# First score quadrant: seeding the second PSUM bank from ScalarE and accumulating the A12 product onto it, with the key-bias evacuation moved from VectorE to ScalarE

A Trainium2 kernel in raw Bass, reviewed for correctness before it was run.

## The reference

~~~python
import numpy as np
import jax
import jax.numpy as jnp
def _softmax(x, axis=-1):
    return jax.nn.softmax(x, axis=axis)
def _gelu(x):
    return jax.nn.gelu(x, approximate=True)
def _silu(x):
    return jax.nn.silu(x)
def _sigmoid(x):
    return jax.nn.sigmoid(x)
def _layernorm(x, axis=-1, eps=1e-5):
    m = jnp.mean(x, axis=axis, keepdims=True)
    v = jnp.var(x, axis=axis, keepdims=True)
    return (x - m) / jnp.sqrt(v + eps)
def _scatter_add(tgt, idx, src, axis=0):
    return tgt.at[idx].add(src)
def _segment_sum(src, seg, n):
    return jax.ops.segment_sum(src, seg, n)
kernel_name = 'mk_conv_seq_d1_conv_nchw512_abba49'
def setup_inputs(seed: int = 0):
    np.random.seed(seed)
    _w = jnp.asarray
    def _rec_inputs():
        import jax
        import jax.numpy as jnp
        _gk = jax.random.key(seed)
        x = 7.22e-05 + 1 * jax.random.normal(jax.random.fold_in(_gk, 1), (16, 512, 32, 32), jnp.float32)
        return x
    x = _rec_inputs()
    def _L0_conv_setup():
        import jax, jax.numpy as jnp
        import numpy as np
        import math
        B, C, H, W = (16, 512, 32, 32)
        GROUPS = 32
        EPS = 1e-05
        def group_norm(x, w, b):
            Bx, Cx, Hx, Wx = x.shape
            xg = x.reshape(Bx, GROUPS, Cx // GROUPS, Hx, Wx)
            mean = xg.mean(axis=(2, 3, 4), keepdims=True)
            var = xg.var(axis=(2, 3, 4), keepdims=True)
            xg = (xg - mean) * jax.lax.rsqrt(var + EPS)
            xn = xg.reshape(Bx, Cx, Hx, Wx)
            return xn * w[None, :, None, None] + b[None, :, None, None]
        key = jax.random.key(seed)
        ks = jax.random.split(key, 4)
        x = jax.random.normal(ks[0], (B, C, H, W), dtype=jnp.float32)
        gn_w = jnp.ones((C,), dtype=jnp.float32)
        gn_b = jnp.zeros((C,), dtype=jnp.float32)
        qkv_w = jax.random.normal(ks[1], (3 * C, C), dtype=jnp.float32) * (1.0 / math.sqrt(C))
        qkv_b = jnp.zeros((3 * C,), dtype=jnp.float32)
        out_w = jax.random.normal(ks[2], (C, C), dtype=jnp.float32) * (1.0 / math.sqrt(C))
        out_b = jnp.zeros((C,), dtype=jnp.float32)
        return {'x': x, 'gn_w': gn_w, 'gn_b': gn_b, 'qkv_w': qkv_w, 'qkv_b': qkv_b, 'out_w': out_w, 'out_b': out_b}
    _L0_conv_all = _L0_conv_setup()
    _L0_conv_in = {k: v for k, v in _L0_conv_all.items() if k in ('gn_w', 'gn_b', 'qkv_w', 'qkv_b', 'out_w', 'out_b', )}
    del _L0_conv_all
    return {
        "x": x,
        "L0_conv_gn_w": _L0_conv_in["gn_w"],
        "L0_conv_gn_b": _L0_conv_in["gn_b"],
        "L0_conv_qkv_w": _L0_conv_in["qkv_w"],
        "L0_conv_qkv_b": _L0_conv_in["qkv_b"],
        "L0_conv_out_w": _L0_conv_in["out_w"],
        "L0_conv_out_b": _L0_conv_in["out_b"],
    }
def reference(x, L0_conv_gn_w, L0_conv_gn_b, L0_conv_qkv_w, L0_conv_qkv_b, L0_conv_out_w, L0_conv_out_b):
    import jax
    import jax.numpy as jnp
    def _L0_conv_ref(x, gn_w, gn_b, qkv_w, qkv_b, out_w, out_b):
        import jax, jax.numpy as jnp
        import numpy as np
        import math
        B, C, H, W = (16, 512, 32, 32)
        GROUPS = 32
        EPS = 1e-05
        def group_norm(x, w, b):
            Bx, Cx, Hx, Wx = x.shape
            xg = x.reshape(Bx, GROUPS, Cx // GROUPS, Hx, Wx)
            mean = xg.mean(axis=(2, 3, 4), keepdims=True)
            var = xg.var(axis=(2, 3, 4), keepdims=True)
            xg = (xg - mean) * jax.lax.rsqrt(var + EPS)
            xn = xg.reshape(Bx, Cx, Hx, Wx)
            return xn * w[None, :, None, None] + b[None, :, None, None]
        Bx, Cx, Hx, Wx = x.shape
        N = Hx * Wx
        h = group_norm(x, gn_w, gn_b)
        hf = h.reshape(Bx, Cx, N)
        qkv = jnp.einsum('oc,bcn->bon', qkv_w, hf) + qkv_b[None, :, None]
        q, k, v = jnp.split(qkv, 3, axis=1)
        q = q.transpose(0, 2, 1)
        v = v.transpose(0, 2, 1)
        scale = 1.0 / math.sqrt(Cx)
        attn = jnp.einsum('bnc,bcm->bnm', q, k) * scale
        attn = jax.nn.softmax(attn, axis=-1)
        o = jnp.einsum('bnm,bmc->bnc', attn, v)
        o = o.transpose(0, 2, 1)
        o = jnp.einsum('oc,bcn->bon', out_w, o) + out_b[None, :, None]
        return x + o.reshape(Bx, Cx, Hx, Wx)
    def _gn(v, G=32, eps=1e-5):
        B_, C_, H_, W_ = v.shape
        g = v.reshape(B_, G, C_ // G, H_, W_)
        m = jnp.mean(g, axis=(2, 3, 4), keepdims=True)
        s = jnp.var(g, axis=(2, 3, 4), keepdims=True)
        return ((g - m) / jnp.sqrt(s + eps)).reshape(v.shape)
    def _ln_c(v, eps=1e-6):
        m = jnp.mean(v, axis=1, keepdims=True)
        s = jnp.var(v, axis=1, keepdims=True)
        return (v - m) / jnp.sqrt(s + eps)
    def _ln_t(v, eps=1e-5):
        m = jnp.mean(v, axis=-1, keepdims=True)
        s = jnp.var(v, axis=-1, keepdims=True)
        return (v - m) / jnp.sqrt(s + eps)
    def _to_tokens(v):
        B_, C_, H_, W_ = v.shape
        return v.reshape(B_, C_, H_ * W_).transpose(0, 2, 1)
    def _from_tokens(t, like):
        B_, C_, H_, W_ = like.shape
        return t.transpose(0, 2, 1).reshape(B_, C_, H_, W_)
    x = _L0_conv_ref(x, L0_conv_gn_w, L0_conv_gn_b, L0_conv_qkv_w, L0_conv_qkv_b, L0_conv_out_w, L0_conv_out_b)
    return x
_drawn_inputs = setup_inputs
def setup_inputs(seed=0):
    import zlib
    import numpy as np
    out = dict(_drawn_inputs(seed))
    spreads = {'L0_conv_gn_w': (1.0, 0.6),
     'L0_conv_gn_b': (0.0, 0.1),
     'L0_conv_qkv_b': (0.0, 0.1),
     'L0_conv_out_b': (0.0, 0.1)}
    factors = {}
    for name, (base, spread) in spreads.items():
        noise = np.random.default_rng([zlib.crc32(name.encode()), seed]).standard_normal(out[name].shape)
        drawn = base * np.exp(spread * noise) if base else spread * noise
        out[name] = jnp.asarray(drawn.astype(out[name].dtype))
    for name, factor in factors.items():
        out[name] = (out[name] * factor).astype(out[name].dtype)
    return out
~~~

## The kernel before

This version passed the check below.

Parts that the change does not touch are left out, as marked.

~~~python
from contextlib import ExitStack
import numpy as np
import concourse.bass as bass
from concourse import mybir
FP32 = mybir.dt.float32
FP32R = mybir.dt.float32r
ALU = mybir.AluOpType
ACT = mybir.ActivationFunctionType
AX = mybir.AxisListType
P = 128
B, C, H, W = 16, 512, 32, 32
N = H * W
GROUPS = 32
EPS = 1e-5
SCALE = 1.0 / float(C) ** 0.5
CT = C // P
MT = N // P
HALF = 512
NB = N // HALF
DMA = 16
FIRST_T, T_UNITS, S_UNITS, V_UNITS, REST = 8, 14, 28, 8, 44
def unit(b, stage):
# ... lines 23 to 25 left out
T_ORDER = [(0, 1), (1, 1), (2, 1), (3, 1), (0, 0), (1, 0), (2, 0), (3, 0)]
A22, S1, A11, S2, S3, A12, S4 = range(7)
PRODUCTS = [(A11, "b11"), (A12, "b21"), (S1, "t1"), (S2, "t2"), (S3, "t3"), (A22, "t4"), (S4, "b22")]
P_A11, P_A12, P_S1, P_S2, P_S3, P_A22, P_S4 = range(7)
T_PRODUCTS = [P_A11, P_S1, P_S2, P_A12, P_S3, P_A22, P_S4]
T_BANK = {P_A11: 2, P_S2: 2, P_S3: 2, P_A22: 2, P_A12: 0, P_S1: 4, P_S4: 4}
G_PLACE = {A11: 0, A12: 1, S1: 2, S2: 3, S3: 4}
G_TILE = {A22: 8, S4: 9}
T_SUM = {S1: (1, 4), S2: (2, 5), S3: (3, 6), S4: (7, 8)}
T_SPLIT = {A22: 0, A11: 2, A12: 4, S1: 6, S2: 8, S3: 10, S4: 12}
H_SPLIT = ({"t1": 1, "t3": 2, "t2": 3, "t4": 4}, {"t1": 1, "t2": 2, "t3": 3, "t4": 4})
SPLIT_AT = {A11: (1, 2), A22: (3, 5), A12: (4, 6), S1: (7,), S2: (8,), S3: (9,), S4: (10,)}
# ... lines 38 to 41 left out
BQ, BK, BV, GW, GB, BO = (CT * i for i in range(6))
def attention_kernel(nc, x, wq, wk, wv, wo_t, cols, block_avg, out):
# ... lines 44 to 47 left out
    with ctx:
        def sb(name, shape, dt=FP32):
            return ctx.enter_context(nc.sbuf_tensor(name, shape, dt))
        def sem(name):
            return ctx.enter_context(nc.semaphore(name))
# ... lines 53 to 79 left out
        stats_d = nc.dram_tensor("stats_d", (C, NB * 6), FP32).ap()
        pair_d = nc.dram_tensor("pair_d", (C, 2), FP32).ap()
        sum_row, inv_row = (nc.dram_tensor(n, (NB, HALF), FP32).ap() for n in ("sum_row", "inv_row"))
        bias_row = nc.dram_tensor("bias_row", (1, N), FP32).ap()
        g_dram = nc.dram_tensor("g_dram", (2, P, 2, C), FP32).ap()
        ring = ctx.enter_context(nc.psum_tensor("ring", [P, 8, HALF], FP32))
# ... lines 86 to 120 left out
        def p_tiles(t, nb, m, count=1):
            at = 16 * nb + m
            return t[:, at:at + count, :]
        t_bank = (0, 1, 2, 4, 3, 5, 6, 7)
        g_bank = [3, 0, 1, 2]
        u_bank = [4, 5, 6, 3]
# ... lines 127 to 141 left out
        s_vec, s_vec_sb = sem("weight_vector_done"), sem("weight_vectors_copied")
        s_unit = sem("unit_done")
        s_stats, s_aggr = sem("stats_done"), sem("channel_stats_done")
        s_affine = sem("affine_step")
# ... lines 146 to 152 left out
        s_dot, s_dotall = sem("key_dot_step"), sem("key_dot_all")
        s_bias_out, s_bias_in, s_kb = sem("key_bias_in_dram"), sem("key_bias_spread"), sem("keybias_done")
        s_a21 = sem("a21_copied")
        s_tsum, s_thi, s_tlo = sem("t_part_summed"), sem("t_part_hi_done"), sem("t_part_lo_done")
        s_tp1, s_tu2, s_tu3, s_ta12 = (sem(f"t_{n}_copied") for n in ("first_product", "second_sum", "third_sum", "a12"))
        s_ta11, s_ta22, s_ta21, s_tsums = sem("t_a11_done"), sem("t_a22_done"), sem("t_a21_done"), sem("t_sums_done")
        s_gsum, s_ghi, s_glo = sem("g_block_summed"), sem("g_sum_hi_done"), sem("g_sum_lo_done")
        s_a22_out, s_s4_out, s_gload = sem("g_a22_in_dram"), sem("g_s4_in_dram"), sem("g_blocks_loaded")
        s_vused = sem("first_v_tiles_used")
        s_p1, s_p2, s_p3 = sem("first_product_copied"), sem("second_sum_copied"), sem("third_sum_copied")
        s_c11, s_c12, s_c21, s_c22 = (sem(f"scores{q}_done") for q in ("11", "12", "21", "22"))
        s_vhi, s_vlo = sem("v_hi_done"), sem("v_lo_done")
        s_rmax = [sem(f"max_step{nb}") for nb in range(NB)]
        s_allmax, s_sub, s_exp = sem("max_all"), sem("max_subtracted"), sem("exp_done")
        s_phi, s_plo = sem("p_hi_done"), sem("p_lo_done")
        s_tree, s_allsum = sem("sum_step"), sem("sum_all")
        s_sum_out, s_sum_in = sem("sums_in_dram"), sem("sums_spread")
        s_own, s_inv_out, s_inv = sem("own_sums_inverted"), sem("inverses_in_dram"), sem("inverses_spread")
        s_shifted = sem("input_shifted")
        s_sent = [sem(f"shifted_input_stored{k}") for k in range(CT)]
        s_scaled = sem("output_scaled")
        s_added = [sem(f"output_added{y}") for y in range(4)]
        s_whole, s_last = sem("last_output_whole"), sem("last_output_stored")
        s_carrier = sem("wait_carrier")
        NORM, GSTEP = 8, 8
        def lone_wait(eng, which, count):
            eng.wait_ge(which, count)
            eng.sem_inc(s_carrier, 1)
        block = ctx.enter_context(nc.Block())
        @block.sync
        def _(sp):
            for k in range(CT):
                for side in range(2):
                    sp.dma_start(raw[0][:, 2 * k + side, :], w_v[0][side][:, k, :]).then_inc(s_w[0][k], DMA)
                if k == 0:
                    sp.dma_start(col[:, :], cols).then_inc(s_col, DMA)
            for k in range(CT):
                sp.dma_start(xs[:, k, :], x_v[0, :, k, :]).then_inc(s_x[k], DMA)
            sp.dma_start(avg[:, :], block_avg).then_inc(s_avg, DMA)
            for k in range(CT):
                for side in range(2):
                    sp.dma_start(raw[1][:, 2 * k + side, :], w_v[1][side][:, k, :]).then_inc(s_w[1][k], DMA)
            def key_bias(b):
                sp.wait_ge(s_dotall, b + 1)
                sp.dma_start(bias_row[:, :], h_full[0:1, 1, :]).then_inc(s_bias_out, DMA)
                sp.wait_ge(s_bias_out, (b + 1) * DMA)
                if b > 0:
                    sp.wait_ge(s_kb, b)
                with nc.allow_non_contiguous_dma(reason="1024 numbers"):
                    sp.dma_start(key_raw[:, :], bias_row[0, :].rearrange("(m p) -> p m", p=P)).then_inc(s_bias_in, DMA)
            def group_stats(n):
# ... lines 204 to 207 left out
                if n > 1:
                    sp.wait_ge(s_scaled, (n - 1) * 8)
                else:
                    sp.wait_ge(s_glo, 1)
                sp.dma_start(of_group[:, :], stats_d.rearrange("(g q) e -> g (q e)", g=GROUPS)).then_inc(s_stats_in, DMA)
# ... lines 213 to 221 left out
            def spread_inverses(b, nb):
# ... lines 223 to 225 left out
                if b + nb > 0:
                    sp.wait_ge(s_scaled, b * 8 + nb * CT)
                else:
                    sp.wait_ge(s_glo, 1)
                sp.dma_start(inv[:, :], inv_row[nb:nb + 1, :].to_broadcast([P, HALF])).then_inc(s_inv, DMA)
# ... lines 231 to 262 left out
        def _(pe):
# ... lines 264 to 273 left out
            def product_high(w, k, banks, tiles=range(CT)):
                pe.wait_ge(s_whi[w], k + 1)
                for i in tiles:
                    nc.tensor.matmul(ring[:, banks[i], :], w_hi[w][:, 2 * k, i * P:(i + 1) * P], w_hi[w][:, 2 * k + 1, :],
                                     start=k == 0, stop=False)
            def product_low(w, k, banks, tiles=range(CT)):
                pe.wait_ge(s_wlo[w], k + 1)
                for i in tiles:
                    cs = slice(i * P, (i + 1) * P)
                    nc.tensor.matmul(ring[:, banks[i], :], w_hi[w][:, 2 * k, cs], w_lo[w][:, 2 * k + 1, :],
                                     start=False, stop=False)
                    a = nc.tensor.matmul(ring[:, banks[i], :], w_lo[w][:, 2 * k, cs], w_hi[w][:, 2 * k + 1, :],
                                         start=False, stop=k == CT - 1)
                    if k == CT - 1:
# ... lines 288 to 297 left out
            def zero_products(count):
                for _ in range(count):
                    nc.tensor.matmul(ring[:, 7, :], zeros[:, 0:P], zeros[:, 0:HALF], start=True, stop=True)
            pe.wait_ge(s_zero, 1)
            zero_products(9)
# ... lines 303 to 313 left out
            product_high(1, 0, u_bank, (CT - 1,))
            product_low(1, 0, u_bank, (CT - 1,))
            product_high(1, 1, u_bank, (CT - 1,))
            product_low(1, 1, u_bank)
            for k in (2, 3):
                product_high(1, k, u_bank)
                product_low(1, k, u_bank)
            def t_bank_free(j):
                if j < 3:
                    pe.wait_ge(s_prod_lo[0], CT)
                elif j < 7:
                    pe.wait_ge(s_prod_lo[1], (1, CT, 2, 3)[j - 3])
                else:
                    pe.wait_ge(s_vec_sb, 3)
            def t_bank_read(b, bank):
                if b == 0:
                    j = t_bank.index(bank)
                    if j < 2:
                        pe.wait_ge(s_a21, j + 1)
                    else:
                        pe.wait_ge(s_tsum, (1, 4, 3, 6, 7, 8)[j - 2])
                elif bank < 6:
                    pe.wait_ge((s_ta11, s_ta12, s_ta21)[bank // 2], (b - 1) * 2 + bank % 2 + 1)
                else:
                    pe.wait_ge(s_scaled, (b - 1) * 8 + bank + 1)
            def first_t_units():
                def step(j, k):
                    i, half = T_ORDER[j]
                    here, cs = slice(half * HALF, (half + 1) * HALF), slice(i % 2 * P, (i % 2 + 1) * P)
                    block = k // 2 + 2 * (i // 2)
                    return three(ring[:, t_bank[j], :], g_hi[:, block, k % 2, cs], g_lo[:, block, k % 2, cs],
                                 h_hi[:, k, here], h_lo[:, k, here], k == 0, k == CT - 1)
                t_bank_free(0)
                for k in range(CT):
                    pe.wait_ge(s_hlo, k + 1)
                    for j in range(3):
                        a = step(j, k)
                        if k == CT - 1:
                            a.then_inc(s_unit, 1)
                    if k == 0:
                        first_vectors()
                for j in range(3, 8):
# ... lines 356 to 359 left out
                    for k in range(CT):
                        a = step(j, k)
                    a.then_inc(s_unit, 1)
            def t_products(b):
                for p in T_PRODUCTS:
                    a, name = PRODUCTS[p]
                    opens = p in (P_A11, P_A12, P_S1)
                    if p == P_A11:
                        pe.wait_ge(s_hlo, b * CT + 2)
                    elif p == P_A12:
                        pe.wait_ge(s_hlo, b * CT + 4)
                    elif name[0] == "t":
                        pe.wait_ge(s_hplo, b * 4 + H_SPLIT[1][name])
                    if b == 1 and p == P_S1:
                        pe.wait_ge(s_glo, 4)
                    if p == P_A22:
                        pe.wait_ge(s_gload, (b - 1) * 2 * DMA + 2 * DMA)
                    for o in range(2):
                        if opens:
                            pe.wait_ge(s_scaled, (b - 1) * 8 + T_BANK[p] + o + 1)
                        elif p == P_S2:
                            pe.wait_ge(s_tp1, (b - 1) * 2 + o + 1)
                        elif p == P_S3:
                            pe.wait_ge(s_tu2, (b - 1) * 2 + o + 1)
                        elif p == P_A22:
                            pe.wait_ge(s_tu3, (b - 1) * 2 + o + 1)
                        else:
                            pe.wait_ge(s_ta22, (b - 1) * 2 + o + 1)
                        for kk in range(2):
                            m = three(ring[:, T_BANK[p] + o, :], g_block(g_hi, r_hi, a, kk, o),
                                      g_block(g_lo, r_lo, a, kk, o), moving(h_hi, r_hi, name, kk),
                                      moving(h_lo, r_lo, name, kk), opens and kk == 0, kk == 1, not opens)
                        m.then_inc(s_unit, 1)
            def score_products(b):
                for p, (a, name) in enumerate(PRODUCTS):
                    own_bank = p in (P_A12, P_S1, P_S4)
                    for i in range(CT):
                        cs = slice(i * P, (i + 1) * P)
                        if i == 0:
                            pe.wait_ge(s_tlo, split_done(b, a))
                            if name[0] == "t":
                                pe.wait_ge(s_hplo, b * 4 + H_SPLIT[b > 0][name])
                        if p in (P_A11, P_A12):
                            t_bank_read(b, 4 * own_bank + i)
                        elif p == P_S1:
                            pe.wait_ge(s_c11, b * 4 + i + 1)
                        elif p == P_S2:
                            pe.wait_ge(s_p1, b * 4 + i + 1)
                        elif p == P_S3:
                            pe.wait_ge(s_p2, b * 4 + i + 1)
                        elif p == P_A22:
                            pe.wait_ge(s_p3, b * 4 + i + 1)
                        else:
                            pe.wait_ge(s_c22, b * 4 + i + 1)
                        at = ring[:, 4 * own_bank + i, :]
                        opens = p in (P_A11, P_A12, P_S1)
                        for kk in range(2):
                            m = three(at, t_part(r_hi, a, kk)[:, cs], t_part(r_lo, a, kk)[:, cs],
                                      moving(h_hi, r_hi, name, kk), moving(h_lo, r_lo, name, kk),
                                      opens and kk == 0, kk == 1, not opens)
                        m.then_inc(s_unit, 1)
            def v_units(b):
                for m in range(MT):
                    ms = slice(m * P, (m + 1) * P)
                    if m < CT:
                        pe.wait_ge(s_c21, b * 4 + m + 1)
                    else:
                        pe.wait_ge(s_c12, b * 4 + m - CT + 1)
                    if b == 0 and m == 0:
                        pe.wait_ge(s_prod_lo[1], CT)
                    for k in range(CT):
                        a = three(ring[:, m, :], h_hi[:, k, ms], h_lo[:, k, ms], u_hi[:, k, :], u_lo[:, k, :],
                                  k == 0, k == CT - 1)
                    a.then_inc(s_unit, 1)
            def output_units(b, nb):
                by_keys = (b, nb) != (B - 1, NB - 1)
# ... lines 436 to 438 left out
                for c, m in steps:
# ... lines 440 to 442 left out
                    if c == 0:
                        pe.wait_ge(s_vlo, b * 8 + m + 1)
                        pe.wait_ge(s_plo, b * 8 + nb * CT + m // 2 + 1)
                    a = three(ring[:, CT * nb + c, :], v_part(r_hi, m)[:, cs], v_part(r_lo, m)[:, cs],
                              p_tiles(r_hi, nb, m)[:, 0, :], p_tiles(r_lo, nb, m)[:, 0, :], m == 0, m == MT - 1)
                    if m == MT - 1:
                        a.then_inc(s_unit, 1)
                    if nb == 1 and by_keys and m == 1 and c == CT - 1:
                        a.then_inc(s_vused, 1)
            for b in range(B):
                if b == 0:
                    first_t_units()
                else:
                    t_products(b)
                score_products(b)
# ... lines 458 to 461 left out
        def _(act):
# ... lines 463 to 466 left out
            def product_part(w, i, dst, src):
                act.wait_ge(s_prod[w], i + 1)
                nc.scalar.activation(dst, src, ACT.Identity).then_inc(s_prod_hi[w], 1)
            def h_hi_part(k):
                nc.scalar.activation(h_hi[:, k, :], xs[:, k, :], ACT.Identity, bias=h_bias[:, k:k + 1],
                                     scale=h_scale[:, k:k + 1]).then_inc(s_hhi, 1)
            def h_full_part(k, done):
# ... lines 474 to 500 left out
            for i in range(CT):
                product_part(0, i, g_rows(g_hi, i), ring[:, g_bank[i], :].rearrange("p (a n) -> p a n", a=2))
            weight_part(1, 2)
            act.wait_ge(s_norm, NORM)
# ... lines 505 to 514 left out
            for i in range(CT):
                product_part(1, i, u_hi[:, i, :], ring[:, u_bank[i], :])
            first_full(3)
            for c in range(CT):
                h_combined_part(0, c)
            act.wait_ge(s_vec_sb, 2)
            def first_a21(kk):
                act.wait_ge(s_unit, kk + 1)
                if kk == 0:
                    act.wait_ge(s_dot, CT)
                nc.scalar.activation(stage[:, t_full["a21"] + kk, :], ring[:, t_bank[kk], :], ACT.Identity,
                                     bias=t_bias[:, kk:kk + 1]).then_inc(s_a21, 1)
            def first_direct_part(a, kk):
                j = {A22: 2, A11: 4, A12: 6}[a] + kk
                i = T_ORDER[j][0]
                act.wait_ge(s_unit, j + 1)
                nc.scalar.activation(t_part(r_hi, a, kk), ring[:, t_bank[j], :], ACT.Identity,
                                     bias=t_bias[:, i:i + 1]).then_inc(s_thi, 1)
            def first_sum_part(a, kk):
                act.wait_ge(s_tsum, T_SUM[a][kk])
                nc.scalar.activation(t_part(r_hi, a, kk), stage[:, t_full[a] + kk, :], ACT.Copy).then_inc(s_thi, 1)
            def g_sum_part(a, n, count):
                act.wait_ge(s_gsum, count)
                if a == S1:
                    act.wait_ge(s_unit, unit(0, "S"))
                if a == S2:
                    act.wait_ge(s_a22_out, 2 * DMA)
                nc.scalar.activation(g_place(g_hi, r_hi, a), g_full[a], ACT.Copy).then_inc(s_ghi, 1)
            def copy_t(b, p, kk, to, i, done):
                act.wait_ge(s_unit, unit(b, "T") + 2 * T_PRODUCTS.index(p) + kk + 1)
                if kk == 0:
                    if p == P_A11:
                        act.wait_ge(s_dot, (b + 1) * CT)
                    else:
                        act.wait_ge(s_hplo, b * 4 + (2 if p == P_A22 else 1))
                nc.scalar.activation(stage[:, to + kk, :], ring[:, T_BANK[p] + kk, :], ACT.Identity,
                                     bias=t_bias[:, i:i + 1]).then_inc(done, 1)
            def t_block_part(b, a, kk, ready):
                act.wait_ge(ready, (b - 1) * 2 + kk + 1)
                nc.scalar.activation(t_part(r_hi, a, kk), stage[:, t_at[a] + kk, :], ACT.Copy).then_inc(s_thi, 1)
            def t_sum_part(b, a):
                act.wait_ge(s_tsums, (b - 1) * 4 + (S1, S2, S3, S4).index(a) + 1)
                nc.scalar.activation(t_part(r_hi, a, 0, 2), t_pair(a), ACT.Copy).then_inc(s_thi, 1)
            def copy_first(b, i):
                act.wait_ge(s_bias_out, (b + 1) * DMA)
                act.wait_ge(s_unit, unit(b, "S") + 4 * P_A11 + i + 1)
                nc.scalar.activation(stage[:, i, :], ring[:, i, :], ACT.Identity).then_inc(s_p1, 1)
            def copy_scores(b, p, i, m, to, done):
                act.wait_ge(s_kb, b + 1)
                if b == 0 and p == P_A22:
                    act.wait_ge(s_glo, 4)
                act.wait_ge(s_unit, unit(b, "S") + 4 * p + i + 1)
                nc.scalar.activation(stage[:, to, :], ring[:, i, :], ACT.Identity,
                                     bias=keybias[:, m:m + 1]).then_inc(done, 1)
            def shift_input(b, k):
                if b == 0 and k == 0:
                    act.wait_ge(s_vec_sb, 3)
                nc.scalar.activation(xs[:, k, :], xs[:, k, :], ACT.Identity,
                                     bias=out_bias[:, k:k + 1]).then_inc(s_shifted, 1)
            def group_std_part(n):
                act.wait_ge(s_gstep, (n - 1) * GSTEP + 2)
                nc.scalar.activation(group_std[:, :], group_veps[:, :], ACT.Sqrt).then_inc(s_gstd, 1)
# ... lines 577 to 581 left out
            def p_part(b, nb, q):
                act.wait_ge(s_exp, b * 8 + nb * CT + q + 1)
                if nb == 0 and q == 0:
                    act.wait_ge(s_unit, unit(b, "V"))
                nc.scalar.activation(p_tiles(r_hi, nb, 2 * q, 2), stage[:, 8 * nb + 2 * q:8 * nb + 2 * q + 2, :],
                                     ACT.Copy).then_inc(s_phi, 1)
            def v_hi_part(b, m):
                if b == 0 and m == 0:
                    act.wait_ge(s_s4_out, 2 * DMA)
                act.wait_ge(s_unit, unit(b, "V") + m + 1)
                nc.scalar.activation(v_part(r_hi, m), ring[:, m, :], ACT.Identity).then_inc(s_vhi, 1)
            for b in range(B):
                if b == 0:
# ... lines 595 to 604 left out
                    for i in range(CT):
                        copy_first(b, i)
                else:
                    for kk in range(2):
                        copy_t(b, P_A11, kk, t_at[A11], kk, s_tp1)
                    for kk in range(2):
                        copy_t(b, P_S2, kk, t_at["a21"], kk, s_tu2)
                    for kk in range(2):
                        t_block_part(b, A11, kk, s_ta11)
                    for kk in range(2):
                        copy_t(b, P_S3, kk, t_at[A22], 2 + kk, s_tu3)
                    for kk in range(2):
                        t_block_part(b, A22, kk, s_ta22)
                        copy_t(b, P_A22, kk, t_at[A12], 2 + kk, s_ta12)
                        t_block_part(b, A12, kk, s_ta12)
                    for i, a in enumerate((S1, S2, S3, S4)):
                        t_sum_part(b, a)
                        copy_first(b, i)
                for k in range(CT):
                    shift_input(b, k)
                act.wait_ge(s_tlo, splits(b + 1))
                for i in range(CT):
                    copy_scores(b, P_S2, i, i, 8 + i, s_p2)
                if b == 0:
                    for n, (a, count) in enumerate(((S1, 5), (S2, 6), (S3, 7), (S4, 8))):
                        g_sum_part(a, n, count)
                for i in range(CT):
                    copy_scores(b, P_S3, i, CT + i, 12 + i, s_p3)
                for i in range(CT):
                    copy_scores(b, P_A22, i, CT + i, CT + i, s_c21)
                if b + 1 < B:
                    group_std_part(b + 1)
                exponential(b, 0, 0)
                p_part(b, 0, 0)
                exponential(b, 0, 1)
# ... lines 640 to 659 left out
                if b + 1 < B:
                    act.wait_ge(s_affine, (b + 1) * 3)
                    act.wait_ge(s_unit, unit(b, "A"))
                    for k in range(CT):
                        if k == 0:
# ... lines 665 to 667 left out
                    for c in range(CT):
                        if c == 0:
                            act.wait_ge(s_unit, unit(b, "A") + CT)
                        h_combined_part(b + 1, c)
        @block.gpsimd
        def _(pool):
# ... lines 674 to 676 left out
            def rows(w, k):
                return raw[0][:, 2 * k:2 * k + 2, :] if w == 0 else wo_rows[k][:, :]
            def add_rows(w):
                sides = 2 - w
# ... lines 681 to 720 left out
            def add_output(b, nb, c):
                n = b * 8 + nb * CT + c
                here = slice(nb * HALF, (nb + 1) * HALF)
                if nb == 0:
                    pool.wait_ge(s_sent[c], (b + 1) * DMA)
                pool.wait_ge(s_scaled, n + 1)
                nc.gpsimd.dma_start(out_v[b, :, c, here], scaled[n % 4][:, :],
                                    accum_op=ALU.add).then_inc(s_added[n % 4], DMA)
# ... lines 729 to 747 left out
        def _(dve):
# ... lines 749 to 829 left out
            def key_bias(n):
                if n == 0:
                    dve.wait_ge(s_bqk, 1)
                dve.wait_ge(s_bias_in, (n + 1) * DMA)
                nc.vector.tensor_scalar(keybias[:, :], key_raw[:, :], bqk[:, :], None, ALU.add).then_inc(s_kb, 1)
            def first_full(k):
                dve.wait_ge(s_even[0], DMA)
# ... lines 837 to 876 left out
            def first_sum(a, kk):
                j = {S1: 2, S2: 4, S3: 4, S4: 6}[a] + kk
                i = T_ORDER[j][0]
                if a in (S1, S3):
                    dve.wait_ge(s_a21, kk + 1)
                    other = t_full["a21"]
                else:
                    summand = {S2: S1, S4: S2}[a]
                    dve.wait_ge(s_tsum, T_SUM[summand][kk])
                    other = t_full[summand]
                if kk == 0:
                    if a == S1:
                        dve.wait_ge(s_dot, CT)
                    else:
                        dve.wait_ge(s_hplo, H_SPLIT[0][{S2: "t3", S3: "t1", S4: "t2"}[a]])
                nc.vector.scalar_tensor_tensor(stage[:, t_full[a] + kk, :], ring[:, t_bank[j], :], t_bias[:, i:i + 1],
                                               stage[:, other + kk, :], ALU.add,
                                               ALU.add if a in (S1, S4) else ALU.subtract).then_inc(s_tsum, 1)
            def first_sum_rest(a, kk):
                dve.wait_ge(s_thi, T_SPLIT[a] + kk + 1)
# ... lines 897 to 915 left out
            def t_block(b, p, kk, to, copied, done):
                dve.wait_ge(copied, (b - 1) * 2 + kk + 1)
                dve.wait_ge(s_unit, unit(b, "T") + 2 * T_PRODUCTS.index(p) + kk + 1)
                nc.vector.tensor_tensor(stage[:, to + kk, :], stage[:, to + kk, :], ring[:, T_BANK[p] + kk, :],
                                        ALU.add).then_inc(done, 1)
            def t_block_rest(b, a, kk):
# ... lines 922 to 924 left out
            def t_sums(b):
                at = (b - 1) * 4
                dve.wait_ge(s_ta22, b * 2)
                dve.wait_ge(s_ta21, b * 2)
                dve.wait_ge(s_hplo, (b + 1) * 4)
                nc.vector.tensor_tensor(t_pair(S1), t_pair("a21"), t_pair(A22), ALU.add).then_inc(s_tsums, 1)
                dve.wait_ge(s_tsums, at + 1)
                nc.vector.tensor_tensor(t_pair(S2), t_pair(A11), t_pair(S1), ALU.subtract).then_inc(s_tsums, 1)
                nc.vector.tensor_tensor(t_pair(S3), t_pair(A11), t_pair("a21"), ALU.subtract).then_inc(s_tsums, 1)
                dve.wait_ge(s_tsums, at + 2)
                dve.wait_ge(s_tlo, splits(b) + 6)
                nc.vector.tensor_tensor(t_pair(S4), t_pair(A12), t_pair(S2), ALU.add).then_inc(s_tsums, 1)
            def t_sum_rest(b, a):
                dve.wait_ge(s_thi, splits(b) + SPLIT_AT[a][0])
                nc.vector.tensor_tensor(t_part(r_lo, a, 0, 2), t_pair(a), t_part(r_hi, a, 0, 2).bitcast(FP32),
                                        ALU.subtract).then_inc(s_tlo, 1)
            def add_first(b, i):
                if i == 0:
                    dve.wait_ge(s_kb, b + 1)
                dve.wait_ge(s_p1, b * 4 + i + 1)
                dve.wait_ge(s_unit, unit(b, "S") + 4 * P_A12 + i + 1)
                nc.vector.scalar_tensor_tensor(stage[:, i, :], ring[:, CT + i, :], keybias[:, i:i + 1], stage[:, i, :],
                                               ALU.add, ALU.add).then_inc(s_c11, 1)
            def add_scores(b, p, i, to, copied, done):
                dve.wait_ge(copied, b * 4 + i + 1)
                dve.wait_ge(s_unit, unit(b, "S") + 4 * p + i + 1)
                nc.vector.tensor_tensor(stage[:, to, :], stage[:, to, :], ring[:, CT + i, :], ALU.add).then_inc(done, 1)
            def max_step(b, nb, step, m, ready, count):
                dve.wait_ge(ready, count)
                first = stage[:, (0, 12)[nb], :]
                if step == 1 and b > 0:
                    dve.wait_ge(s_added[nb], b * 2 * DMA)
                if step > 1:
                    dve.wait_ge(s_rmax[nb], b * 7 + step - 1)
                    first = run_max[nb][:, :]
                nc.vector.tensor_tensor(run_max[nb][:, :], first, stage[:, 8 * nb + m, :], ALU.max).then_inc(s_rmax[nb], 1)
            def subtract_max(b, nb, q):
                if q == 0:
# ... lines 963 to 970 left out
            def v_rest(b, m):
                dve.wait_ge(s_vhi, b * 8 + m + 1)
                nc.vector.tensor_tensor(v_part(r_lo, m), ring[:, m, :], v_part(r_hi, m).bitcast(FP32),
                                        ALU.subtract).then_inc(s_vlo, 1)
            def sum_tree(b, nb):
# ... lines 976 to 989 left out
            def scale_output(b, nb, c):
                n = b * 8 + nb * CT + c
                dve.wait_ge(s_inv, (b * 2 + nb + 1) * DMA)
                dve.wait_ge(s_unit, unit(b, "A") + nb * CT + c + 1)
                if b == B - 1 and nb == 1:
                    dve.wait_ge(s_whole, c + 1)
                elif n >= 4:
                    dve.wait_ge(s_added[n % 4], n // 4 * DMA)
                nc.vector.tensor_tensor(scaled[n % 4][:, :], ring[:, CT * nb + c, :], inv[:, :],
                                        ALU.mult).then_inc(s_scaled, 1)
            def whole_output(nb, c):
                n = (B - 1) * 8 + nb * CT + c
                here = slice(nb * HALF, (nb + 1) * HALF)
                dve.wait_ge(s_shifted, B * CT)
                dve.wait_ge(s_scaled, n + 1)
                nc.vector.tensor_tensor(xs[:, c, here], xs[:, c, here], scaled[n % 4][:, :],
                                        ALU.add).then_inc(s_whole, 1)
# ... lines 1007 to 1038 left out
            for b in range(B):
                more = b + 1 < B
                if b == 0:
# ... lines 1042 to 1048 left out
                    for kk in range(2):
                        first_direct_rest(A11, kk)
                    for kk in range(2):
                        for a in (S1, S2, S3):
                            first_sum(a, kk)
                    for kk in range(2):
                        first_direct_rest(A12, kk)
                    h_combined_rest(0, 1)
                    for kk in range(2):
                        first_sum(S4, kk)
                    for a in (S1, S2):
                        for kk in range(2):
                            first_sum_rest(a, kk)
                    key_bias(b)
                    for i in range(CT):
                        add_first(b, i)
                        if i > 0:
                            max_step(b, 0, i, i, s_c11, b * 4 + i + 1)
                    for kk in range(2):
                        first_sum_rest(S3, kk)
                    h_combined_rest(0, 3)
                    for kk in range(2):
                        first_sum_rest(S4, kk)
                    g_sums()
                else:
                    for kk in range(2):
                        t_block(b, P_A12, kk, t_at[A11], s_tp1, s_ta11)
                    for kk in range(2):
                        t_block_rest(b, A11, kk)
                    for kk in range(2):
                        t_block(b, P_S1, kk, t_at[A22], s_tu3, s_ta22)
                    for kk in range(2):
                        t_block_rest(b, A22, kk)
                        t_block_rest(b, A12, kk)
                    for kk in range(2):
                        t_block(b, P_S4, kk, t_at["a21"], s_tu2, s_ta21)
                    t_sums(b)
                    t_sum_rest(b, S1)
                    key_bias(b)
                    add_first(b, 0)
                    t_sum_rest(b, S2)
                    for i in range(1, CT):
                        add_first(b, i)
                        max_step(b, 0, i, i, s_c11, b * 4 + i + 1)
                    t_sum_rest(b, S3)
                    t_sum_rest(b, S4)
                if more:
                    for q in range(CT * NB):
                        stats_part(b + 1, q)
                if b == 0:
                    for n, a in enumerate((S1, S2, S3, S4)):
                        g_sum_rest(a, n)
                for i in range(CT):
                    add_scores(b, P_S1, i, 12 + i, s_p3, s_c22)
                    if i > 0:
                        max_step(b, 1, i, CT + i, s_c22, b * 4 + i + 1)
                for i in range(CT):
                    max_step(b, 0, CT + i, CT + i, s_c21, b * 4 + i + 1)
# ... lines 1107 to 1154 left out
def kernel(x, L0_conv_gn_w, L0_conv_gn_b, L0_conv_qkv_w, L0_conv_qkv_b, L0_conv_out_w, L0_conv_out_b):
# ... lines 1156 to 1169 left out
    ins = [nc.dram_tensor(n, a.shape, mybir.dt.from_np(a.dtype), kind="ExternalInput").ap() for n, a in arrays.items()]
    out = nc.dram_tensor("out", (B, C, N), FP32, kind="ExternalOutput").ap()
# ... lines 1172 to 1175 left out
~~~

## The change

The top-left score block is the sum of the A11 and A12 products plus a per-key bias. Instead of copying A11 to SBUF and having VectorE add the second bank to it, ScalarE now copies A11 from bank `i` into bank `CT + i`. TensorE then accumulates A12 on top of that copy, and ScalarE evacuates the finished sum with the key bias through `copy_scores`. This removes four VectorE additions per image, and the shared helper `t_bank_free_at` lets ScalarE wait for the target bank just as TensorE did.

~~~diff
--- before.py
+++ after.py
@@ -177,8 +177,15 @@
         NORM, GSTEP = 8, 8
         def lone_wait(eng, which, count):
             eng.wait_ge(which, count)
             eng.sem_inc(s_carrier, 1)
+        def t_bank_free_at(b, bank):
+            if b == 0:
+                j = t_bank.index(bank)
+                return (s_a21, j + 1) if j < 2 else (s_tsum, (1, 4, 3, 6, 7, 8)[j - 2])
+            if bank < 6:
+                return (s_ta11, s_ta12, s_ta21)[bank // 2], (b - 1) * 2 + bank % 2 + 1
+            return s_scaled, (b - 1) * 8 + bank + 1
         block = ctx.enter_context(nc.Block())
         @block.sync
         def _(sp):
             for k in range(CT):
@@ -325,18 +332,9 @@
                     pe.wait_ge(s_prod_lo[1], (1, CT, 2, 3)[j - 3])
                 else:
                     pe.wait_ge(s_vec_sb, 3)
             def t_bank_read(b, bank):
-                if b == 0:
-                    j = t_bank.index(bank)
-                    if j < 2:
-                        pe.wait_ge(s_a21, j + 1)
-                    else:
-                        pe.wait_ge(s_tsum, (1, 4, 3, 6, 7, 8)[j - 2])
-                elif bank < 6:
-                    pe.wait_ge((s_ta11, s_ta12, s_ta21)[bank // 2], (b - 1) * 2 + bank % 2 + 1)
-                else:
-                    pe.wait_ge(s_scaled, (b - 1) * 8 + bank + 1)
+                pe.wait_ge(*t_bank_free_at(b, bank))
             def first_t_units():
                 def step(j, k):
                     i, half = T_ORDER[j]
                     here, cs = slice(half * HALF, (half + 1) * HALF), slice(i % 2 * P, (i % 2 + 1) * P)
@@ -398,10 +396,12 @@
                         if i == 0:
                             pe.wait_ge(s_tlo, split_done(b, a))
                             if name[0] == "t":
                                 pe.wait_ge(s_hplo, b * 4 + H_SPLIT[b > 0][name])
-                        if p in (P_A11, P_A12):
-                            t_bank_read(b, 4 * own_bank + i)
+                        if p == P_A11:
+                            t_bank_read(b, i)
+                        elif p == P_A12:
+                            pe.wait_ge(s_p1, b * 4 + i + 1)
                         elif p == P_S1:
                             pe.wait_ge(s_c11, b * 4 + i + 1)
                         elif p == P_S2:
                             pe.wait_ge(s_p1, b * 4 + i + 1)
@@ -411,9 +411,9 @@
                             pe.wait_ge(s_p3, b * 4 + i + 1)
                         else:
                             pe.wait_ge(s_c22, b * 4 + i + 1)
                         at = ring[:, 4 * own_bank + i, :]
-                        opens = p in (P_A11, P_A12, P_S1)
+                        opens = p in (P_A11, P_S1)
                         for kk in range(2):
                             m = three(at, t_part(r_hi, a, kk)[:, cs], t_part(r_lo, a, kk)[:, cs],
                                       moving(h_hi, r_hi, name, kk), moving(h_lo, r_lo, name, kk),
                                       opens and kk == 0, kk == 1, not opens)
@@ -555,11 +555,11 @@
             def t_sum_part(b, a):
                 act.wait_ge(s_tsums, (b - 1) * 4 + (S1, S2, S3, S4).index(a) + 1)
                 nc.scalar.activation(t_part(r_hi, a, 0, 2), t_pair(a), ACT.Copy).then_inc(s_thi, 1)
             def copy_first(b, i):
-                act.wait_ge(s_bias_out, (b + 1) * DMA)
+                act.wait_ge(*t_bank_free_at(b, CT + i))
                 act.wait_ge(s_unit, unit(b, "S") + 4 * P_A11 + i + 1)
-                nc.scalar.activation(stage[:, i, :], ring[:, i, :], ACT.Identity).then_inc(s_p1, 1)
+                nc.scalar.activation(ring[:, CT + i, :], ring[:, i, :], ACT.Identity).then_inc(s_p1, 1)
             def copy_scores(b, p, i, m, to, done):
                 act.wait_ge(s_kb, b + 1)
                 if b == 0 and p == P_A22:
                     act.wait_ge(s_glo, 4)
@@ -620,8 +620,11 @@
                     for i, a in enumerate((S1, S2, S3, S4)):
                         t_sum_part(b, a)
                         copy_first(b, i)
                 for k in range(CT):
+                    if k == 0:
+                        act.wait_ge(s_bias_out, (b + 1) * DMA)
+                    copy_scores(b, P_A12, CT + k, k, k, s_c11)
                     shift_input(b, k)
                 act.wait_ge(s_tlo, splits(b + 1))
                 for i in range(CT):
                     copy_scores(b, P_S2, i, i, 8 + i, s_p2)
@@ -937,15 +940,8 @@
             def t_sum_rest(b, a):
                 dve.wait_ge(s_thi, splits(b) + SPLIT_AT[a][0])
                 nc.vector.tensor_tensor(t_part(r_lo, a, 0, 2), t_pair(a), t_part(r_hi, a, 0, 2).bitcast(FP32),
                                         ALU.subtract).then_inc(s_tlo, 1)
-            def add_first(b, i):
-                if i == 0:
-                    dve.wait_ge(s_kb, b + 1)
-                dve.wait_ge(s_p1, b * 4 + i + 1)
-                dve.wait_ge(s_unit, unit(b, "S") + 4 * P_A12 + i + 1)
-                nc.vector.scalar_tensor_tensor(stage[:, i, :], ring[:, CT + i, :], keybias[:, i:i + 1], stage[:, i, :],
-                                               ALU.add, ALU.add).then_inc(s_c11, 1)
             def add_scores(b, p, i, to, copied, done):
                 dve.wait_ge(copied, b * 4 + i + 1)
                 dve.wait_ge(s_unit, unit(b, "S") + 4 * p + i + 1)
                 nc.vector.tensor_tensor(stage[:, to, :], stage[:, to, :], ring[:, CT + i, :], ALU.add).then_inc(done, 1)
@@ -1060,9 +1056,8 @@
                         for kk in range(2):
                             first_sum_rest(a, kk)
                     key_bias(b)
                     for i in range(CT):
-                        add_first(b, i)
                         if i > 0:
                             max_step(b, 0, i, i, s_c11, b * 4 + i + 1)
                     for kk in range(2):
                         first_sum_rest(S3, kk)
@@ -1084,12 +1079,10 @@
                         t_block(b, P_S4, kk, t_at["a21"], s_tu2, s_ta21)
                     t_sums(b)
                     t_sum_rest(b, S1)
                     key_bias(b)
-                    add_first(b, 0)
                     t_sum_rest(b, S2)
                     for i in range(1, CT):
-                        add_first(b, i)
                         max_step(b, 0, i, i, s_c11, b * 4 + i + 1)
                     t_sum_rest(b, S3)
                     t_sum_rest(b, S4)
                 if more:
~~~

## The check

The check is the build for the chip, then a run in the instruction-level simulator with its race detector on. The run must end, and the outputs must be finite and agree with the reference within bounds. The ways it can end:

A. it passes
B. a data race: two accesses to the same memory (SBUF, PSUM or DRAM) that nothing orders, a PSUM bank conflict among them
C. a semaphore race: a wait that different increments can meet, or an increment or clear that is not ordered with a wait and can change what the wait sees
D. deadlock or hang: instructions wait on each other for ever, whether the build finds the cycle, the simulator stops, or the run times out
E. NaN or inf turns up in an output or on the way
F. wrong values: finite, but they differ from the reference by more than the check allows
G. a read of memory that was never written or still holds another tile's data, or an access out of bounds
H. the build refuses the kernel: no space, an operand or instruction that the hardware rules do not allow, or a check of the builder such as low-precision accumulation
I. the chip stops the program with an error

## The review, before the run

**Bank reuse before the seed write.** `copy_first` now writes `ring[:, CT + i, :]` after `act.wait_ge(*t_bank_free_at(b, CT + i))`.
- For b = 0, banks 4, 5, 6, 7 sit at j = 3, 5, 6, 7, so the waits are `s_tsum` 4, 6, 7, 8. These match the last `first_sum` readers (S1 kk=1, S3 kk=1, S4 kk=0, S4 kk=1).
- For b > 0, banks 4 and 5 wait on `s_ta21`, raised by the `P_S4` `t_block` that reads bank `4 + kk`. Banks 6 and 7 wait on `s_scaled` at `(b-1)*8 + bank + 1`, which is output c = bank − 4 of nb = 1.

All of these are safe.

**Accumulating on a ScalarE write.** `opens = p in (P_A11, P_S1)` makes A12 run without a start. The Trainium skill's PSUM page says ScalarE writes leave the written-bits alone, and that a matmul without the first flag adds where the bit is set. The last matmuls into banks 4–7 (T units, or output units for banks 6 and 7) cover all 128 partitions and 512 columns, so every bit is set and A12 adds to the seed. The last argument `not opens` is now true for A12, as it already was for the other accumulating products.

**Seed order.** A12 waits `s_p1 >= b*4+i+1`, which follows the seed copy. S2 waits on the same count before it touches bank `i`. Safe.

**Stage reuse.** The `s_bias_out` wait moved to the first `copy_scores(b, P_A12, ...)`, which is now the first writer of `stage[:, 0..3]`. `s_kb` protects `keybias`. `s_c11` still gets four increments per image, now from ScalarE, and `max_step` waits on it before reading the rows. Safe.

**The unit count in the new `copy_scores` call.** This place deserves the least trust. The call is `copy_scores(b, P_A12, CT + k, k, k, s_c11)`. Inside, `i` serves twice: as the bank in `ring[:, i, :]`, and in `act.wait_ge(s_unit, unit(b, "S") + 4 * p + i + 1)`. Earlier callers used banks 0–3, where bank and unit index agree. Here the bank is `CT + k`.

Let U = `unit(b, "S")`.
- A11 brings `s_unit` to U+4, and A12 brings it to U+8.
- A12's unit k finishes at U + 4 + k + 1. The removed `add_first` waited for exactly that: `4 * P_A12 + i + 1`.
- The new call waits for U + 4·1 + (4 + k) + 1 = U + 9 + k, which is the completion of **S1's** unit k.

S1's unit 0 cannot start early. TensorE executes `pe.wait_ge(s_c11, b * 4 + i + 1)` before it. The only producer of `s_c11` is now this same `copy_scores`, because `add_first` is gone.

At b = 0:
- ScalarE waits for `s_unit` ≥ U+9.
- TensorE stands at U+8, waiting for `s_c11` ≥ 1, which is still 0.
- Later TensorE work cannot raise `s_unit`, since its stream is in order.
- VectorE stops at `max_step` i = 1, waiting for `s_c11` ≥ 2.

Nothing breaks the cycle. It closes on the first image, before any output is complete.

**What could fail earlier.** The A11 copies and A12 products before this point are ordered as shown above. PSUM-to-PSUM fp32 on ScalarE is a legal operand pair. No new allocation is made. No unordered access or build refusal comes first.

**Numerics.** The sum is regrouped in fp32: A11 plus the A12 partials, then the bias. The change is negligible.

Chances: A 2%, B 2%, C 1%, D 92%, E 0.5%, F 1%, G 0.5%, H 1%, I 0%.

Forecast: D.

## The result

The version deadlocked.

~~~text
DeadlockException: Deadlock detected!
simulate(): machine quiescent with 43 timeline(s) still parked — deadlock:
  core 0 I-11442: parked on SemWait { wait: SyncWait { sync_type: semaphore, id: 144, ant_name: Some("unit_done"), wait_mode: sem_ge_imm, wait_value: Some(17), wait_reg: None }, receive_overhead_ns: 8 }
  core 0 I-11444: parked on DeviceAcquire { device: Engine { engine: Activation, component: WAIT_STAGE }, role: OTHER, parts: DeviceParts { mask: 65535, mode: 0 } }
  core 0 I-11446: parked on DeviceAcquire { device: Engine { engine: Activation, component: WAIT_STAGE }, role: OTHER, parts: DeviceParts { mask: 65535, mode: 0 } }
  core 0 I-1168: parked on DeviceAcquire { device: Engine { engine: PE, component: WAIT_STAGE }, role: OTHER, parts: DeviceParts { mask: 65535, mode: 0 } }
  core 0 I-1168: parked on SemWait { wait: SyncWait { sync_type: semaphore, id: 192, ant_name: Some("scores11_done"), wait_mode: sem_ge_imm, wait_value: Some(1), wait_reg: None }, receive_overhead_ns: 29 }
  core 0 I-1169: parked on DeviceAcquire { device: Engine { engine: PE, component: WAIT_STAGE }, role: OTHER, parts: DeviceParts { mask: 65535, mode: 0 } }
  core 0 I-1170: parked on DeviceAcquire { device: Engine { engine: PE, component: WAIT_STAGE }, role: OTHER, parts: DeviceParts { mask: 65535, mode: 0 } }
  core 0 I-1171: parked on DeviceAcquire { device: Engine { engine: PE, component: WAIT_STAGE }, role: OTHER, parts: DeviceParts { mask: 65535, mode: 0 } }
  core 0 I-1172: parked on DeviceAcquire { device: Engine { engine: PE, component: WAIT_STAGE }, role: OTHER, parts: DeviceParts { mask: 65535, mode: 0 } }
  core 0 I-1173: parked on DeviceAcquire { device: Engine { engine: PE, component: WAIT_STAGE }, role: OTHER, parts: DeviceParts { mask: 65535, mode: 0 } }
  core 0 I-1175: parked on DeviceAcquire { device: Engine { engine: PE, component: WAIT_STAGE }, role: OTHER, parts: DeviceParts { mask: 65535, mode: 0 } }
  core 0 I-1176: parked on DeviceAcquire { device: Engine { engine: PE, component: WAIT_STAGE }, role: OTHER, parts: DeviceParts { mask: 65535, mode: 0 } }
  core 0 I-1183: parked on DeviceAcquire { device: Engine { engine: PE, component: WAIT_STAGE }, role: OTHER, parts: Dev
~~~

## The repair

A later version passed the same check. Against the failing version:

~~~diff
--- before.py
+++ after.py
@@ -553,24 +553,24 @@
                 act.wait_ge(ready, (b - 1) * 2 + kk + 1)
                 nc.scalar.activation(t_part(r_hi, a, kk), stage[:, t_at[a] + kk, :], ACT.Copy).then_inc(s_thi, 1)
             def t_sum_part(b, a):
                 act.wait_ge(s_tsums, (b - 1) * 4 + (S1, S2, S3, S4).index(a) + 1)
                 nc.scalar.activation(t_part(r_hi, a, 0, 2), t_pair(a), ACT.Copy).then_inc(s_thi, 1)
             def copy_first(b, i):
                 act.wait_ge(*t_bank_free_at(b, CT + i))
                 act.wait_ge(s_unit, unit(b, "S") + 4 * P_A11 + i + 1)
                 nc.scalar.activation(ring[:, CT + i, :], ring[:, i, :], ACT.Identity).then_inc(s_p1, 1)
-            def copy_scores(b, p, i, m, to, done):
+            def copy_scores(b, p, i, m, to, done, bank=0):
                 act.wait_ge(s_kb, b + 1)
                 if b == 0 and p == P_A22:
                     act.wait_ge(s_glo, 4)
                 act.wait_ge(s_unit, unit(b, "S") + 4 * p + i + 1)
-                nc.scalar.activation(stage[:, to, :], ring[:, i, :], ACT.Identity,
+                nc.scalar.activation(stage[:, to, :], ring[:, bank + i, :], ACT.Identity,
                                      bias=keybias[:, m:m + 1]).then_inc(done, 1)
             def shift_input(b, k):
                 if b == 0 and k == 0:
                     act.wait_ge(s_vec_sb, 3)
                 nc.scalar.activation(xs[:, k, :], xs[:, k, :], ACT.Identity,
                                      bias=out_bias[:, k:k + 1]).then_inc(s_shifted, 1)
             def group_std_part(n):
                 act.wait_ge(s_gstep, (n - 1) * GSTEP + 2)
                 nc.scalar.activation(group_std[:, :], group_veps[:, :], ACT.Sqrt).then_inc(s_gstd, 1)
@@ -617,19 +617,19 @@
                         t_block_part(b, A22, kk, s_ta22)
                         copy_t(b, P_A22, kk, t_at[A12], 2 + kk, s_ta12)
                         t_block_part(b, A12, kk, s_ta12)
                     for i, a in enumerate((S1, S2, S3, S4)):
                         t_sum_part(b, a)
                         copy_first(b, i)
                 for k in range(CT):
                     if k == 0:
                         act.wait_ge(s_bias_out, (b + 1) * DMA)
-                    copy_scores(b, P_A12, CT + k, k, k, s_c11)
+                    copy_scores(b, P_A12, k, k, k, s_c11, CT)
                     shift_input(b, k)
                 act.wait_ge(s_tlo, splits(b + 1))
                 for i in range(CT):
                     copy_scores(b, P_S2, i, i, 8 + i, s_p2)
                 if b == 0:
                     for n, (a, count) in enumerate(((S1, 5), (S2, 6), (S3, 7), (S4, 8))):
                         g_sum_part(a, n, count)
                 for i in range(CT):
                     copy_scores(b, P_S3, i, CT + i, 12 + i, s_p3)
~~~

## Which parts matter

Each of these was run through the same check:

- only the part of the repair at lines 562 to 562 (from `def copy_scores(b, p, i, m, to, done):`) of the failing version: deadlocked, as before
- the repair without its part at lines 567 to 567 (from `nc.scalar.activation(stage[:, to, :], ring[:, i, :], ACT.Identity,`) of the failing version: gave wrong values ("output 0 (16, 512, 32, 32): relative error 7.552e-02 (under 2e-2 is asked for); farthest at (4, 212, 5, 11): -1.693299412727356 for -3.7579455375671387")
- the repair without its part at lines 626 to 626 (from `copy_scores(b, P_A12, CT + k, k, k, s_c11)`) of the failing version: deadlocked, as before

## Why

**The fault.** `copy_scores` uses its argument `i` for two things: the unit count in `act.wait_ge(s_unit, unit(b, "S") + 4 * p + i + 1)` and the bank in `ring[:, i, :]`. The callers the change left alone pass 0 to 3, where unit index and bank agree. The new call `copy_scores(b, P_A12, CT + k, k, k, s_c11)` passes `CT + k`. That is right for the bank, but four too many for the unit.

**The arithmetic, for b = 0 and k = 0.** `FIRST_T` is 8, and eight T units precede the score products. So `unit(0, "S")` is 8, although the body of `unit` is left out above. `P_A12` is 1. The call waits for 8 + 4 + 4 + 1 = 17, the `wait_value: Some(17)` on `unit_done` in the tool text. The A12 unit for k = 0 completes at 13. Units 9 to 12 are A11, 13 to 16 are A12, and 17 is unit 0 of the S1 product.

**Code order.** In TensorE's stream, `score_products` runs A11, then A12, then S1. Before its first S1 unit it executes `pe.wait_ge(s_c11, b * 4 + i + 1)`, which is `s_c11` ≥ 1. In ScalarE's stream, the four `copy_first` calls of the image come first. Next come the wait on `s_bias_out` and the `copy_scores` call for k = 0.

**Who waits for whom.** ScalarE stands at its k = 0 call and waits for unit 17. TensorE holds unit 17 but stands in front of it, waiting for `scores11_done` ≥ 1. The change took `add_first` out of VectorE, so the only increments of `s_c11` in the code printed above are those attached to ScalarE's parked copy and to the three copies of the same loop behind it. Each waits for the other for ever. The tool prints both waits: `unit_done` at 17, and `scores11_done` at 1 on a PE instruction. The Activation and PE lines reading `WAIT_STAGE` are instructions parked for their engines' wait stages. The list is cut off, so VectorE's position is not shown.

**The repair.** It separates the two roles.
- Line 626 passes `k` as the index and `CT` as the bank. For k = 0 the wait becomes 13, which A12 reaches without any `s_c11`.
- Line 567 reads `ring[:, bank + i, :]`.
- Line 562 adds the parameter with a default of 0, so the older callers are unchanged.

**What the part runs decide.**
- Line 562 alone deadlocked as before, because the call still passes `CT + k`.
- The repair without line 626 also deadlocked. Line 626 is the line that breaks the cycle.
- The repair without line 567 ended with wrong values, relative error 7.552e-02. By the code, the wait is then right but the copy reads bank `k`, which holds A11 alone. The first score quadrant lacks A12.

So line 626 cures the hang, line 567 keeps the right bank, and line 562 only makes the call possible. The repair with line 562 left out was not run. This is a cure and not a silenced check: the wait names the unit whose result is read, as the removed `add_first` did.

**What has nothing to do with it.** The seed write into bank `CT + i`, the A12 product without a start, `t_bank_free_at` and the moved `s_bias_out` wait all stay as they are in the version that passed.

**Not settled.** The tool does not print the value of `s_unit` at the stop. That it was 16 follows from the code.

## On a chip

It would hang on a chip as well: ScalarE and TensorE would wait on semaphores that only the other's later instruction can raise, and the execute would end in a timeout. This rests on the code, and on the Trainium skill's "TensorE: Matmul & The Clock Gate", which says that matmuls stay in program order and only weight loads are pulled ahead. No chip run is shown.

## The review in hindsight

The review was right. The deciding step was to notice that `i` "serves twice" in `copy_scores`, to substitute `CT + k` into the unit formula, and to compare the result with the count the removed `add_first` used: "U + 4·1 + (4 + k) + 1 = U + 9 + k, which is the completion of **S1's** unit k".

It then asked who raises unit U + 9, found TensorE's `pe.wait_ge(s_c11, b * 4 + i + 1)` in front of it, and noted that `s_c11` had lost its other producer. With U = 8 this gives exactly the tool's two waits, 17 on `unit_done` and 1 on `scores11_done`.

Its findings on the seed write, the written-bits and the bank waits agree with the repaired version, which keeps all of them and passes. No real flaw shows.

## What to carry to other kernels

When a new call reuses a helper, list every place where each argument is used. An index that served as both bank number and completion count gives one wrong value as soon as the two differ. Put the call's numbers into each wait and compare them with the wait of the code it replaces. When the producer of a semaphore moves to another engine, check that nothing this engine waits for before it makes an increment lies behind another engine's wait for that increment. When splitting such an argument, change both uses: here correcting only the count ended the hang but read the wrong bank.
